# Start-up of the expert loop on the tensor engine: order of the first row transposes, weight-address preparation and filler matmuls

A Trainium2 kernel in raw Bass, reviewed for correctness before it was run.

## The reference

~~~python
import numpy as np
import jax
import jax.numpy as jnp
def _softmax(x, axis=-1):
    return jax.nn.softmax(x, axis=axis)
def _gelu(x):
    return jax.nn.gelu(x, approximate=True)
def _silu(x):
    return jax.nn.silu(x)
def _sigmoid(x):
    return jax.nn.sigmoid(x)
def _layernorm(x, axis=-1, eps=1e-05):
    m = jnp.mean(x, axis=axis, keepdims=True)
    v = jnp.var(x, axis=axis, keepdims=True)
    return (x - m) / jnp.sqrt(v + eps)
def _scatter_add(tgt, idx, src, axis=0):
    return tgt.at[idx].add(src)
def _segment_sum(src, seg, n):
    return jax.ops.segment_sum(src, seg, n)
kernel_name = 'mk_vit_tower_d1_tok_img768_r4_a660a4'
def setup_inputs(seed: int=0):
    np.random.seed(seed)
    _w = jnp.asarray
    def _rec_inputs():
        import jax
        import jax.numpy as jnp
        _rk = jax.random.key(seed)
        x = -0.00016672 + 0.999947 * jax.random.normal(jax.random.fold_in(_rk, 1), (64, 3, 96, 96), jnp.float32)
        return x
    x = _rec_inputs()
    def _L0_tok_setup():
        import jax, jax.numpy as jnp
        import numpy as np
        P = 16
        EMBED_DIM = 192
        key = jax.random.key(seed)
        k1, k2 = jax.random.split(key)
        x = jax.random.normal(k1, (64, 3, 96, 96), dtype=jnp.float32)
        W = jax.random.normal(k2, (3 * P * P, EMBED_DIM), dtype=jnp.float32) * (1.0 / np.sqrt(3 * P * P))
        return {'x': x, 'W': W}
    _L0_tok_all = _L0_tok_setup()
    _L0_tok_in = {k: v for k, v in _L0_tok_all.items() if k in ('W',)}
    del _L0_tok_all
    def _L0_attn_setup():
        import jax, jax.numpy as jnp
        import numpy as np
        import math
        N_EMBED = 192
        N_HEAD = 12
        BLOCK_SIZE = 512
        B, T = (4, 512)
        key = jax.random.key(seed)
        ks = jax.random.split(key, 5)
        x = jax.random.normal(ks[0], (B, T, N_EMBED), dtype=jnp.float32)
        s = 1.0 / math.sqrt(N_EMBED)
        W_attn = jax.random.uniform(ks[1], (3 * N_EMBED, N_EMBED), minval=-s, maxval=s, dtype=jnp.float32)
        b_attn = jax.random.uniform(ks[2], (3 * N_EMBED,), minval=-s, maxval=s, dtype=jnp.float32)
        W_o = jax.random.uniform(ks[3], (N_EMBED, N_EMBED), minval=-s, maxval=s, dtype=jnp.float32)
        b_o = jax.random.uniform(ks[4], (N_EMBED,), minval=-s, maxval=s, dtype=jnp.float32)
        return {'x': x, 'W_attn': W_attn, 'b_attn': b_attn, 'W_o': W_o, 'b_o': b_o}
    _L0_attn_all = _L0_attn_setup()
    _L0_attn_in = {k: v for k, v in _L0_attn_all.items() if k in ('W_attn', 'b_attn', 'W_o', 'b_o')}
    del _L0_attn_all
    def _L0_ffn_setup():
        import jax, jax.numpy as jnp
        import numpy as np
        E, C, F, K = (8, 192, 768, 2)
        key = jax.random.key(seed)
        k0, k1, k2, k3 = jax.random.split(key, 4)
        B, T = (8, 512)
        return {'x': jax.random.normal(k0, (B, T, C), jnp.float32), 'router_w': jax.random.normal(k1, (E, C), jnp.float32) * 0.02, 'w1': jax.random.normal(k2, (E, C, F), jnp.float32) * 0.02, 'b1': jnp.zeros((E, F), jnp.float32), 'w2': jax.random.normal(k3, (E, F, C), jnp.float32) * 0.02, 'b2': jnp.zeros((E, C), jnp.float32)}
    _L0_ffn_all = _L0_ffn_setup()
    _L0_ffn_in = {k: v for k, v in _L0_ffn_all.items() if k in ('router_w', 'w1', 'b1', 'w2', 'b2')}
    del _L0_ffn_all
    return {'x': x, 'L0_tok_W': _L0_tok_in['W'], 'L0_attn_W_attn': _L0_attn_in['W_attn'], 'L0_attn_b_attn': _L0_attn_in['b_attn'], 'L0_attn_W_o': _L0_attn_in['W_o'], 'L0_attn_b_o': _L0_attn_in['b_o'], 'L0_ffn_router_w': _L0_ffn_in['router_w'], 'L0_ffn_w1': _L0_ffn_in['w1'], 'L0_ffn_b1': _L0_ffn_in['b1'], 'L0_ffn_w2': _L0_ffn_in['w2'], 'L0_ffn_b2': _L0_ffn_in['b2']}
def reference(x, L0_tok_W, L0_attn_W_attn, L0_attn_b_attn, L0_attn_W_o, L0_attn_b_o, L0_ffn_router_w, L0_ffn_w1, L0_ffn_b1, L0_ffn_w2, L0_ffn_b2):
    import jax
    import jax.numpy as jnp
    def _L0_tok_ref(x, W):
        import jax, jax.numpy as jnp
        import numpy as np
        P = 16
        EMBED_DIM = 192
        B, C, H, Wd = x.shape
        xp = x.reshape(B, C, H // P, P, Wd // P, P)
        xp = jnp.transpose(xp, (0, 2, 4, 3, 5, 1))
        xp = xp.reshape(B, H // P * (Wd // P), P * P * C)
        return jnp.einsum('bnd,de->bne', xp, W)
    def _L0_attn_ref(x, W_attn, b_attn, W_o, b_o):
        import jax, jax.numpy as jnp
        import numpy as np
        import math
        N_EMBED = 192
        N_HEAD = 12
        BLOCK_SIZE = 512
        B, T = (4, 512)
        Bsz, Tlen, C = x.shape
        hd = C // N_HEAD
        qkv = x @ W_attn.T + b_attn
        q, k, v = jnp.split(qkv, 3, axis=2)
        q = q.reshape(Bsz, Tlen, N_HEAD, hd).transpose(0, 2, 1, 3)
        k = k.reshape(Bsz, Tlen, N_HEAD, hd).transpose(0, 2, 1, 3)
        v = v.reshape(Bsz, Tlen, N_HEAD, hd).transpose(0, 2, 1, 3)
        att = jnp.einsum('bhqd,bhkd->bhqk', q, k) * (1.0 / math.sqrt(hd))
        causal = jnp.tril(jnp.ones((Tlen, Tlen), dtype=bool))
        att = jnp.where(causal[None, None], att, -jnp.inf)
        att = jax.nn.softmax(att, axis=-1)
        y = jnp.einsum('bhqk,bhkd->bhqd', att, v)
        y = y.transpose(0, 2, 1, 3).reshape(Bsz, Tlen, C)
        return y @ W_o.T + b_o
    def _L0_ffn_ref(x, router_w, w1, b1, w2, b2):
        import jax, jax.numpy as jnp
        import numpy as np
        E, C, F, K = (8, 192, 768, 2)
        B, T, Cc = x.shape
        flat = x.reshape(-1, Cc)
        logits = flat @ router_w.T
        probs = jax.nn.softmax(logits.astype(jnp.float32), axis=-1)
        top_w, top_i = jax.lax.top_k(probs, K)
        top_w = (top_w / top_w.sum(-1, keepdims=True)).astype(x.dtype)
        out = jnp.zeros_like(flat)
        for e in range(E):
            w_e = jnp.sum(top_w * (top_i == e), axis=-1)[:, None]
            h = jax.nn.gelu(flat @ w1[e] + b1[e], approximate=False)
            out = out + w_e * (h @ w2[e] + b2[e])
        return out.reshape(B, T, Cc)
    h = _L0_tok_ref(x, L0_tok_W)
    h = h + _L0_attn_ref(_layernorm(h, axis=-1), L0_attn_W_attn, L0_attn_b_attn, L0_attn_W_o, L0_attn_b_o)
    h = h + _L0_ffn_ref(_layernorm(h, axis=-1), L0_ffn_router_w, L0_ffn_w1, L0_ffn_b1, L0_ffn_w2, L0_ffn_b2)
    return h
_drawn_inputs = setup_inputs
def setup_inputs(seed=0):
    import zlib
    import numpy as np
    out = dict(_drawn_inputs(seed))
    spreads = {'L0_ffn_b1': (0.0, 0.374), 'L0_ffn_b2': (0.0, 0.1)}
    factors = {}
    for name, (base, spread) in spreads.items():
        noise = np.random.default_rng([zlib.crc32(name.encode()), seed]).standard_normal(out[name].shape)
        drawn = base * np.exp(spread * noise) if base else spread * noise
        out[name] = jnp.asarray(drawn.astype(out[name].dtype))
    for name, factor in factors.items():
        out[name] = (out[name] * factor).astype(out[name].dtype)
    return out
~~~

## The kernel before

This version passed the check below.

Parts that the change does not touch are left out, as marked.

~~~python
from contextlib import ExitStack
import numpy as np
import concourse.bass as bass
from concourse import mybir
F32 = mybir.dt.float32
F16 = mybir.dt.float16
BF16 = mybir.dt.bfloat16
U32 = mybir.dt.uint32
ALU = mybir.AluOpType
ACT = mybir.ActivationFunctionType
AX = mybir.AxisListType
B, CIN, IMG, PATCH = 64, 3, 96, 16
SIDE = IMG // PATCH
T = SIDE * SIDE
C, HEADS = 192, 12
HD = C // HEADS
E, F = 8, 768
DTOK = CIN * PATCH * PATCH
KT = DTOK // 128
TI = 3
TT = TI * T
NT = -(-B // TI)
HC = C // 2
HCP = 112
CA, CB = 128, C - 128
CX = CB + 2
HH = HEADS // 2
GH = 3
NG = HEADS // GH
KEYS = GH * T
GC = GH * HD
VD = HD + 1
VG = NG * VD
WQKV = 2 * C + GH * VG
FC = F // 128
LAST = B * T - (NT - 1) * TT
TOPK = 2
ST_ = 128
NS = TOPK * B * T // ST_ + E - 1
GAP, SECOND, ROW = C, C + 1, C + 2
SPARE = NS * ST_
HALF = NT // 2
BLANK = HALF * TT
S_X, S_W = 2.0 ** 8, 2.0 ** 10
S_XW = S_X * S_W
S_Q, S_V, S_P, S_G = 2.0 ** 6, 2.0 ** 8, 2.0 ** 12, 2.0 ** 6
EPS = 1e-5
PRODUCTS = [(0, 0), (0, 1), (1, 0)]
LAST_COLUMN = 2 * 127
LOW_A = C + CB
BLOCKS = (0, LOW_A, CA)
HIGH_A, LOWER_A, BOTH_B, HIGH_B_ONES = range(4)
UP_PRODUCTS = [(0, 0, HIGH_A), (0, 0, LOWER_A), (1, 0, HIGH_A), (0, 1, BOTH_B), (1, 1, HIGH_B_ONES)]
ROUTER_PRODUCTS = UP_PRODUCTS[:4] + [(1, 1, BOTH_B)]
AHEAD = 3
XBUF = 3
WTOK_PIECES = 3
FETCHED = 7
# ... lines 59 to 61 left out
def build(nc, xt, wtok, wqkv, wo, wr, b1, w1, w2, idf, idh, selq, causal, kmask, eid,
# ... lines 63 to 65 left out
    with ctx:
        def sb(name, shape, dt=F32):
            return ctx.enter_context(nc.sbuf_tensor(name, shape, dt))
        def sem(name):
            return ctx.enter_context(nc.semaphore(name))
        HS = sb("H", [128, NT * C])
        H = HS[0:TT, :]
        XRING, VRING, XSLOTS, WSLOTS = 4, 4, 8, 3
        XN = sb("XN", [HC + 1, XRING * 4 * TT], F16)
        W1 = [sb(f"W1{p}", [128, E * 2 * F], F16) for p in "hl"]
        B1 = [sb(f"B1{p}", [E, F], F16) for p in "hl"]
        W2E = FC * C + C
        W2 = [sb(f"W2{p}", [128, E * W2E], F16) for p in "hl"]
        ST = sb("ST", [TT, 2 * NT * 6])
        MEAN, VAR, DM, LNV, HV, RS = [sb(n, [TT, 2 * NT]) for n in ("MEAN", "VAR", "DM", "LNV", "HV", "RS")]
        SCALE = sb("SCALE", [128, 1])
        EPSV = sb("EPSV", [TT, 1])
        ONE = sb("ONE", [2, 128], F16)
        IDF = sb("IDF", [128, 128])
        IDH = sb("IDH", [128, 128], F16)
        SELQ = sb("SELQ", [T, 128], BF16)
        CAUS = sb("CAUS", [T, T], BF16)
        KM = sb("KM", [HC, 2])
        EID = sb("EID", [TT, E])
        WA = [sb(f"WA{p}", [HC + 1, 2 * WQKV], F16) for p in "hl"]
        WO = [sb(f"WO{p}", [HC + 1, 2 * C], F16) for p in "hl"]
        WR = [sb(f"WR{p}", [128, 2 * E], F16) for p in "hl"]
        WSTG = sb("WSTG", [128, WSLOTS * F])
        XW = KT * TT
        REG = sb("REG", [128, max((4 + XBUF) * XW, NT * ROW)])
        XHL = REG[:, 4 * XW:(4 + XBUF) * XW].bitcast(F16)
        XS = [REG[:, n * XW:(n + 1) * XW] for n in range(4)]
        XS += [W1[1][:, 2 * (E * F - n * XW):2 * (E * F - (n - 1) * XW)].bitcast(F32) for n in range(XSLOTS - 4, 0, -1)]
        RB = REG[0:TT, 0:NT * ROW]
        RBH = RB.bitcast(F16)
        KROW = 2 * 2 * TT
        KBR = sb("KBR", [128, 1500])
        KB = KBR[0:HC, 0:2 * KROW]
        WT = [W2[0][:, E * W2E - (2 - p) * KT * C:E * W2E - (1 - p) * KT * C] for p in range(2)]
# ... lines 105 to 108 left out
        YO = [after(C) for _ in range(2)]
        BEFORE = after(64).bitcast(F16)[0:TT]
        ONES = after(64).bitcast(F16)[0:TT]
        IOTA = after(64).bitcast(F16)[0:TT]
        TILENO, CODE, SPAREROW, REAL = after(NS), after(TOPK * NT)[0:TT], after(NS), after(1)[0:TT]
        EXPF, EXPI = after(NS), after(NS).bitcast(mybir.dt.int32)
        CNTI = after(E).bitcast(mybir.dt.int32)
        CUM = [after(2 * E) for _ in range(2)]
        START = after(E)
        ISFIRST, UPPER, UNUSED, TWICE, GATE = [after(NS) for _ in range(5)]
        SOURCE, TARGET = [after(NS).bitcast(U32) for _ in range(2)]
        JUNK2 = after(1)[0:1]
        UNITY = after(1)[0:TT]
        DW = TI * (TT + T)
        PTR = sb("PTR", [128, 2 * NG * DW])
        PT = [PTR[0:KEYS, p * NG * DW:(p + 1) * NG * DW].bitcast(F16) for p in range(2)]
        SMALL = [(wtok, WT, 128, KT * C), (wqkv, WA, HC + 1, 2 * WQKV), (wo, WO, HC + 1, 2 * C), (wr, WR, 128, 2 * E),
                 (b1, B1, E, F)]
        RAW, LANDED, at = [], [], E * W2E
        for src, _, rows, cols in SMALL:
            raw = W2[1][:, at - 2 * cols:at].bitcast(F32)
            RAW.append(raw[0:rows, :])
            LANDED.append(raw[0:src.shape[0], :])
            at -= 2 * cols
        G = PTR[:, 0:2 * F]
        GP = [PTR[:, (2 + p) * F:(3 + p) * F].bitcast(F16) for p in range(2)]
        XRS = 4
        XR = [REG[:, 6 * 2 * C + n * ROW:6 * 2 * C + (n + 1) * ROW] for n in range(XRS)]
# ... lines 137 to 141 left out
        XF = [sb(f"XF{n}", [TT, 2 * C]) for n in (1, 2)]
        XP = sb("XP", [TT, 2 * 2 * C], F16)
        QM = sb("QM", [HC, 2 * 2 * DW])
        VP = sb("VP", [TT, VRING * GH * 2 * VG], F16)
        VB = sb("VB", [KEYS, VRING * TI * GH * 2 * VG], F16)
        LG = sb("LG", [TT, NT * E])
        MX = sb("MX", [TT, 2 * HEADS])
        PR = sb("PR", [TT, 2 * HEADS * T])
        RD = sb("RD", [TT, 2 * HEADS])
        YF = sb("YF", [TT, 2 * C])
        YT = sb("YT", [128, 2 * 4 * ST_], F16)
        XT = sb("XT", [128, 2 * 3 * TT], F16)
        OH = WSTG[0:TT, 0:TOPK * NT * E]
        OWN = WSTG[0:TT, TOPK * NT * E:2 * TOPK * NT * E]
        SLOTS = WSTG[0:TT, 4 * NT * E:5 * NT * E]
        CHOSEN = WSTG[0:TT, 5 * NT * E:5 * NT * E + NT * E // 2].bitcast(F16)
        SAME, REST = PR[:, 0:NT * E], PR[:, NT * E:2 * NT * E]
        PASSED = WSTG[:, 6 * NT * E:6 * NT * E + NS * (E - 1)]
        RT = PR[:, 2 * NT * E:2 * NT * E + 8 * NT]
        SLOTF, HIGH, LOW, SLOTI, BITS = [PR[:, 2 * NT * E + (8 + 2 * n) * NT:2 * NT * E + (10 + 2 * n) * NT] for n in range(5)]
        SLOTI, BITS = SLOTI.bitcast(U32), BITS.bitcast(U32)
        HSTEP = NS + 1
        APART = VB[0:TT, TOPK * NT * HSTEP:TOPK * NT * HSTEP + 18 * ST_]
        AT_LOW = PTR[0:TT, 0:TOPK * NT * ST_ // 2].bitcast(F16)
        AT_HIGH = VB[0:TT, 0:TOPK * NT * HSTEP]
        PSA = ctx.enter_context(nc.psum_tensor("PSA", [128, 8 * 512], F32))
        def bank(n, rows, cols, dt=F32):
            v = PSA[0:rows, n * 512:(n + 1) * 512]
            return (v.bitcast(dt) if dt != F32 else v)[:, 0:cols]
        const_in, consts_set = sem("const_in"), sem("consts_set")
# ... lines 172 to 203 left out
        CONSTS = [(IDF, idf), (IDH, idh), (SELQ, selq), (CAUS, causal), (KM, kmask), (EID, eid)]
        LATER = [(REAL, real), (BEFORE, before), (TILENO, tileno), (IOTA, iota), (CODE, codes), (SPAREROW, spare)]
        CHOICE, GATES, COUNTED = 14, 18, 14
        FILLS = 10
        V_IN = 16 * TI * GH
        RELOADS = 6
# ... lines 210 to 255 left out
        PIECES = 2 * E
        PROJ, ROUT = 208, 448
# ... lines 258 to 265 left out
        FIRST_NORM, GROUP = 8, 4
        PAIRED = NT - 6
        PAIRS = [(t, t + 1) for t in range(PAIRED, NT, 2)]
        SMALL_AT, CONSTS_AT = {6: 1, 7: 2, 8: 3, 9: 4}, 10
        EMBEDDED = {11: -6, 13: -5, 15: -4, 17: -3, 19: -2, 21: -1}
        def has(t):
            return 0 <= t < NT
        def norm2_at(i):
            return [t for t in (i - 6, i - 5) if 0 <= t < PAIRED and i == t + 5 + (t % GROUP == 0)]
        def norm2_upto(i):
            return sum(len(norm2_at(j - 1)) for j in range(i + 1))
        def group_end(t):
            return has(t) and (t % GROUP == GROUP - 1 or t == NT - 1)
        def group(t):
            return 2 + t // GROUP
        NORMS = [(0, FIRST_NORM), (FIRST_NORM, NT)]
# ... lines 282 to 284 left out
        def down_biases(p, row):
            return W2[p][row:row + 1, :].rearrange("p (e c) -> p e c", e=E)[:, :, FC * C:]
        PARTS = [(0, 13), (13, 26), (26, TOPK * NT)]
        def at_low(a, b):
# ... lines 289 to 298 left out
        def _(sp):
# ... lines 300 to 343 left out
            for i in range(-2, NT):
                for n in pieces(i - 1):
                    if n + WSLOTS < 2 * PIECES:
                        weights(n + WSLOTS)
                if has(i + 2) and i % 2 == 0:
                    values_in(i + 2)
            def residual_out(a, b):
# ... lines 351 to 387 left out
        def _(gp):
# ... lines 389 to 444 left out
            def gather_rows(s):
                need(gp, xr_mm, s - XRS + 1)
                need(gp, gate_done, s - XRS + 1)
                gp.indirect_dma_start(out=XR[s % XRS], out_offset=None, in_=xrows,
                                      in_offset=bass.IndirectOffsetOnAxis(ap=SOURCE[:, s:s + 1], axis=0)).then_inc(rows_in[s % XRS], 16)
            def store_rows(s):
                gp.wait_ge(y_done, s + 1)
                gp.indirect_dma_start(out=yrows, out_offset=bass.IndirectOffsetOnAxis(ap=TARGET[:, s:s + 1], axis=0),
                                      in_=YO[s % 2], in_offset=None).then_inc(y_stored[s % 2], 16)
            gp.wait_ge(rows_stored, 16 * 5)
            gp.wait_ge(table, 1)
# ... lines 456 to 632 left out
        def _(dve):
# ... lines 634 to 650 left out
            def variances(n):
# ... lines 652 to 659 left out
                dve.wait_ge(mv_done, 9 * n + 3)
                nc.vector.tensor_scalar(mean, mean, 0.5, None, ALU.mult).then_inc(mv_done, 1)
                nc.vector.scalar_tensor_tensor(dm, dm, 0.25 * C, dm, ALU.mult, ALU.mult).then_inc(mv_done, 1)
                dve.wait_ge(mv_done, 9 * n + 5)
# ... lines 664 to 730 left out
            def piece_lo(n):
                to, at, raw = piece(n)
                dve.wait_ge(w_hi, n + 1)
                rows, cols = CB if n < PIECES and n % 2 else 128, raw.shape[1]
                low(to[1][0:rows, at:at + cols], raw[0:rows], S_W, to[0][0:rows, at:at + cols]).then_inc(w_lo, 1)
            def step(i):
                if has(i):
# ... lines 738 to 845 left out
            last = CHOSEN[:, (NT - 1) * E:NT * E]
            nc.vector.tensor_scalar(last, last, REAL[:, 0:1], None, ALU.mult).then_inc(route, 1)
            carry = RB.rearrange("p (t c) -> p t c", c=ROW)
            dve.wait_ge(gap_exp, 1)
# ... lines 850 to 857 left out
            dve.wait_ge(ones_set, 3)
            nc.vector.tensor_scalar(CNTI, bank(7, ST_, E), float(ST_ - 1), None, ALU.add).then_inc(count, 1)
            dve.wait_ge(count, 1)
            nc.vector.tensor_scalar(CNTI, CNTI, 7, None, ALU.logical_shift_right).then_inc(count, 1)
            dve.wait_ge(count, 2)
            nc.vector.tensor_copy(CUM[0][:, E:2 * E], CNTI).then_inc(count, 1)
# ... lines 864 to 868 left out
            cum = CUM[1]
            nc.vector.tensor_scalar(START, cum[:, E - 1:2 * E - 1], float(ST_), None, ALU.mult).then_inc(count, 1)
            dve.wait_ge(rank_mm, 2)
            dve.wait_ge(count, 7)
# ... lines 873 to 881 left out
            dve.wait_ge(count, 11)
            nc.vector.tensor_scalar(BITS, SLOTI, 7, None, ALU.logical_shift_right).then_inc(count, 1)
            dve.wait_ge(count, 12)
            nc.vector.tensor_copy(HIGH, BITS).then_inc(count, 1)
# ... lines 886 to 908 left out
            found, first = bank(5, ST_, NS), bank(4, ST_, NS)
            nc.vector.tensor_scalar(SOURCE, found, float(BLANK), None, ALU.add).then_inc(table, 1)
            nc.vector.tensor_scalar(ISFIRST, first, 0.0, None, ALU.not_equal).then_inc(table, 1)
            nc.vector.scalar_tensor_tensor(UNUSED, found, 0.0, SPAREROW, ALU.is_equal, ALU.mult).then_inc(table, 1)
            nc.vector.tensor_scalar(UPPER, found, 0.0, -2.0, ALU.is_gt, ALU.mult).then_inc(table, 1)
# ... lines 914 to 919 left out
            dve.wait_ge(table, 7)
            nc.vector.tensor_scalar(TARGET, TWICE, 2.0 * BLANK + 1, None, ALU.add).then_inc(table, 1)
            def rows_out(s):
                u = s % 2
# ... lines 924 to 936 left out
            def gated(s):
                dve.wait_ge(down_mm, s + 1)
                dve.wait_ge(gate_done, s + 1)
                need(dve, y_stored[s % 2], 16 * (s // 2))
                nc.vector.tensor_scalar(YO[s % 2], bank(4 + s % 2, ST_, C), GATE[:, s:s + 1], None, ALU.mult).then_inc(y_done, 1)
            rows_out(0)
            rows_out(1)
# ... lines 944 to 963 left out
        def _(pe):
            def embed(t):
# ... lines 966 to 968 left out
                for k in range(KT):
                    if t == 0 and k % (KT // WTOK_PIECES) == 0:
                        pe.wait_ge(wtok_lo, k // (KT // WTOK_PIECES) + 1)
                    for a, b in PRODUCTS:
# ... lines 973 to 1040 left out
                need(pe, yf_done, t)
                need(pe, h2_done, t - 1)
                need(pe, lg_done, min(norm2_upto(t), PAIRED - 1))
                for g in range(NG):
                    n = 0
                    o = bank(6, 128, HEADS * VD)[:, g * GH * VD:(g + 1) * GH * VD].rearrange("p (h d) -> p h d", h=GH)
                    for b in range(TI):
                        for p, q in PRODUCTS:
                            at = (t % 2 * NG + g) * DW + b * TT
                            ins = nc.tensor.matmul(o, PT[p][:, at:at + 128], value_blocks(t)[:, b, :, q, g, :],
                                                   start=n == 0, stop=n == 3 * TI - 1)
                            n += 1
                ins.then_inc(o_mm, 1)
            def transpose_y(t):
                need(pe, yf_done, t + 1)
                need(pe, ytl_done, t)
                need(pe, n1_done, upto(t + 5))
                need(pe, n2_done, norm2_upto(t + 1))
                y = two(YF, t, C)
                for n in range(2):
                    ins = nc.tensor.transpose(y_transposed()[:, n, :], y[:, n * HC:(n + 1) * HC], IDF[0:TT, 0:TT])
                ins.then_inc(yt_mm, 1)
            def project(t):
                need(pe, ytl_done, t + 1)
                need(pe, h2_done, t)
                need(pe, yf_done, t + 1)
                need(pe, lg_done, min(norm2_upto(t + 1), PAIRED - 1))
                n = 0
                for c in range(2):
                    for a, b in PRODUCTS:
                        at = t % 2 * 4 * ST_ + (2 * a + c) * ST_
                        ins = nc.tensor.matmul(bank(project_bank(t), TT, 512)[:, PROJ:PROJ + C], YT[0:HC + 1, at:at + TT], WO[b][:, c * C:(c + 1) * C], start=n == 0, stop=n == 5)
                        n += 1
                ins.then_inc(op_mm, 1)
            def pair_transpose(t):
                if t == PAIRS[2][0]:
                    pe.wait_ge(last_lo, 2)
                else:
                    pe.wait_ge(n2_lo, 2 * (t + 2))
                pe.wait_ge(qh_done, NT)
                pe.wait_ge(kh_done, 2 * NT)
                pe.wait_ge(sub_done, NT)
                if t == PAIRS[2][0]:
                    pe.wait_ge(n2_done, PAIRS[1][0])
                for m in range(2):
                    for n, at in enumerate(BLOCKS):
                        ins = nc.tensor.transpose(bank(pair_bank(t), 128, 6 * TT, F16)[:, (3 * m + n) * TT:(3 * m + n + 1) * TT],
                                                  rows2(t + m, at, 128), IDH[0:TT, 0:TT])
                ins.then_inc(n2_mm, 2)
            def pair_router(t):
                pe.wait_ge(n2_done, t + 2)
                pe.wait_ge(lg_done, t)
                for m in range(2):
                    for k, (a, c, n) in enumerate(ROUTER_PRODUCTS):
                        ins = nc.tensor.matmul(bank(router_bank(t), TT, 512)[:, ROUT + m * E:ROUT + (m + 1) * E],
                                               pair_xt(t)[:, (3 * m + n) * TT:(3 * m + n + 1) * TT],
                                               WR[a][:, c * E:(c + 1) * E], start=k == 0, stop=k == len(ROUTER_PRODUCTS) - 1)
                ins.then_inc(r_mm, 2)
            def router(i, t, second=0):
                need(pe, n2_done, t + 1)
                need(pe, lg_done, t - second)
                if t < PAIRED - 1:
                    need(pe, h2_done, upto(i - 1))
                    need(pe, yf_done, upto(i))
                else:
                    pe.wait_ge(sub_done, NT)
                for k, (a, c, n) in enumerate(ROUTER_PRODUCTS):
                    ins = nc.tensor.matmul(bank(router_bank(t), TT, 512)[:, ROUT + second * E:ROUT + (second + 1) * E], two(XT, t, 3 * TT)[:, n * TT:(n + 1) * TT],
                                           WR[a][:, c * E:(c + 1) * E], start=k == 0, stop=k == len(ROUTER_PRODUCTS) - 1)
                ins.then_inc(r_mm, 1)
            def unread(n):
                for _ in range(n):
                    nc.tensor.matmul(bank(1, 128, 512), W1[0][:, 0:128], W1[0][:, 0:512], start=True, stop=True)
            def step(i):
                late = i == NT - 2
                if late:
                    pe.wait_ge(w_hi, PIECES)
                    need(pe, vl_done, NT)
                scores(i)
                if has(i - 2):
                    project(i - 2)
                if has(i - 1):
                    outputs(i - 1)
                if has(i + 3):
                    v(i + 3)
                for n, t in enumerate(norm2_at(i - 1)):
                    if late:
                        unread(2)
                    norm2_transpose(i, t, n)
                if has(i + 2):
                    qk(i + 2, (0, 1))
                if late:
                    unread(3)
                transpose_probs(i)
                if has(i + 2):
                    qk(i + 2, (2, 3))
                for n, t in enumerate(norm2_at(i - 1)):
                    if late:
                        unread(2)
                    router(i, t, n)
                if has(i + 4):
                    norm1_transpose(i + 4)
                if has(i - 1):
                    transpose_y(i - 1)
            def early(i):
                if has(i + 3):
                    v(i + 3)
                if has(i + 2):
                    qk(i + 2, (0, 1))
                    qk(i + 2, (2, 3))
                if has(i + 4):
                    norm1_transpose(i + 4)
            for t in range(NT):
                embed(t)
                if t == CONSTS_AT:
                    pe.wait_ge(const_in, 16 * len(CONSTS))
                    pe.wait_ge(small_lo, len(SMALL) - 1)
                    pe.wait_ge(consts_set, FILLS)
                if t in EMBEDDED:
                    early(EMBEDDED[t])
            for i in range(NT - 1):
                step(i)
            scores(NT - 1)
            project(NT - 3)
            outputs(NT - 2)
            norm2_transpose(NT - 1, PAIRED - 1)
            unread(1)
            transpose_probs(NT - 1)
            transpose_y(NT - 2)
            router(NT - 1, PAIRED - 1)
            unread(3)
            outputs(NT - 1)
            project(NT - 2)
            unread(2)
            transpose_y(NT - 1)
            unread(3)
            project(NT - 1)
            unread(11)
            pair_transpose(PAIRS[0][0])
            unread(6)
            pair_router(PAIRS[0][0])
            pair_transpose(PAIRS[1][0])
            unread(1)
            pair_transpose(PAIRS[2][0])
            pair_router(PAIRS[1][0])
            unread(3)
            pair_router(PAIRS[2][0])
            unread(18)
            pe.wait_ge(route, CHOICE)
            pe.wait_ge(ones_set, 1)
            pe.wait_ge(later_in, 16 * len(LATER))
            pe.wait_ge(n1_done, NT)
            pe.wait_ge(h2_done, NT)
            for t in range(NT):
                ins = nc.tensor.matmul(bank(7, ST_, E), ONES, CHOSEN[:, t * E:(t + 1) * E], start=t == 0, stop=t == NT - 1)
            ins.then_inc(rank_mm, 1)
            nc.tensor.matmul(bank(6, TT, NT * E), BEFORE[:, 0:TT], CHOSEN, start=True, stop=False)
            for d in range(1, NT):
                ins = nc.tensor.matmul(bank(6, TT, NT * E)[:, d * E:NT * E], ONES[:, 0:TT], CHOSEN[:, 0:(NT - d) * E], start=False, stop=d == NT - 1)
            ins.then_inc(rank_mm, 1)
            unread(28)
            def placed(n, to, start, stop):
                rows = TT if n % NT < NT - 1 else LAST
                return nc.tensor.matmul(bank(to, ST_, NS), AT_LOW[0:rows, n * ST_:(n + 1) * ST_],
                                        AT_HIGH[0:rows, n * HSTEP:n * HSTEP + NS], start=start, stop=stop)
            for p, (a, b) in enumerate(PARTS):
                unread((4, 10, 0)[p])
                if p < 2:
                    pe.wait_ge(low_placed, p + 1)
                else:
                    pe.wait_ge(apart, b - a + 1)
                pe.wait_ge(coded, p + 1)
                for n in range(a, b):
                    ins = placed(n, 5, n == 0, n == TOPK * NT - 1)
                for n in range(a, min(b, NT)):
                    placed(n, 4, n == 0, n == NT - 1)
            ins.then_inc(table_mm, 1)
            def transpose_rows(s):
                pe.wait_ge(rows_in[s % XRS], 16 * (s // XRS + 1))
                need(pe, xt_done, 2 * s - 2)
                x = XR[s % XRS].bitcast(F16)
                for n, at in enumerate(BLOCKS):
                    ins = nc.tensor.transpose(bank(6 + s % 2, 128, 3 * ST_, F16)[:, n * ST_:(n + 1) * ST_], x[:, at:at + 128], IDH[:, :])
                ins.then_inc(xr_mm, 1)
            def w1_at(e, f):
                rows = {(0, 0): 128, (1, 0): 128, (0, 1): 128, (1, 1): CX}
                return {(p, c): W1[p][0:n, ds(e * (2 * F) + (c * F + f * 128), 128)] for (p, c), n in rows.items()}
            def w2_at(e, f):
                if f == FC:
                    return [W2[0][0:2, ds(e * W2E + FC * C, C)]]
                return [W2[p][:, ds(e * W2E + f * C, C)] for p in range(2)]
            def address(ap, skip):
                start = nc.lookup_mloc(ap.tensor).addr + skip
                nc.lower_val(ap.offset * 2 + start, [mybir.EngineType.PE])
            def up_addresses(e, f):
                for ap in w1_at(e, f).values():
                    address(ap, LAST_COLUMN)
            def down_addresses(e, f):
                for ap in w2_at(e, f):
                    address(ap, 0)
            def up(s, u, e, below):
                pe.wait_ge(xt_done, 2 * s + 2)
                need(pe, gelu_done, s - 1)
                for f in range(FC):
                    w = f % (FC // 2) * ST_
                    weights = w1_at(e, f)
                    for k, (a, c, n) in enumerate(UP_PRODUCTS):
                        at = (u * 4 + n) * ST_
                        rows = CX if n == HIGH_B_ONES else 128
                        ins = nc.tensor.matmul(bank(2 * u + f // (FC // 2), 128, FC // 2 * ST_)[:, w:w + ST_],
                                               weights[a, c], YT[0:rows, at:at + ST_], start=k == 0, stop=k == len(UP_PRODUCTS) - 1)
                    if below is not None:
                        down_addresses(below, f)
                if below is not None:
                    down_addresses(below, FC)
                ins.then_inc(up_mm, 1)
            def down(s, u, e, ahead):
                pe.wait_ge(gl_done, s + 1)
                need(pe, y_done, s - 1)
                for f in range(FC):
                    weights = w2_at(e, f)
                    for a, b in PRODUCTS:
                        at = (u * FC + f) * ST_
                        nc.tensor.matmul(bank(4 + u, ST_, C), GP[a][:, at:at + ST_], weights[b],
                                         start=(f, a, b) == (0, 0, 0), stop=False)
                    if ahead is not None:
                        up_addresses(ahead, f)
                ins = nc.tensor.matmul(bank(4 + u, ST_, C), ONE[:, :], w2_at(e, FC)[0], start=False, stop=True)
                ins.then_inc(down_mm, 1)
            def experts(s, n):
                return nc.values_load_multi_w_load_instructions(EXPI[0:1, ds(s, n)], [mybir.EngineType.PE],
                                                                min_val=0, max_val=E - 1,
                                                                skip_runtime_bounds_check_because="the table counts E - 1 comparisons")[1]
            pe.wait_ge(chosen, 3)
            pe.wait_ge(bias_in, 16 * 3)
            pe.wait_ge(ones_set, 5)
            expert = {}
            def load_experts(s, n):
                expert.update(zip(range(s, s + n), experts(s, n)))
            load_experts(0, AHEAD)
            unread(14)
            transpose_rows(0)
            transpose_rows(1)
            for s in range(2):
                for f in range(FC):
                    up_addresses(expert[s], f)
                up(s, s, expert[s], None)
                transpose_rows(s + 2)
            for f in range(FC):
                up_addresses(expert[2], f)
            for s in range(NS):
                u = s % 2
                if s + 2 < NS:
                    up(s + 2, u, expert[s + 2], expert[s])
                if s + AHEAD < NS:
                    load_experts(s + AHEAD, 1)
                if s + 4 < NS:
                    transpose_rows(s + 4)
                down(s, u, expert[s], expert[s + 3] if s + 3 < NS else None)
def kernel(**inputs):
    import ml_dtypes
    import concourse.bacc as bacc
    from concourse.bass_utils import run_bass_kernel_spmd
    def arr(name):
        return np.asarray(inputs[name])
    def ones_row(w, bias):
        cols = w.shape[1]
        r = np.zeros((HCP, 2, cols), w.dtype)
        r[0:HC] = w.reshape(2, HC, cols).transpose(1, 0, 2)
        r[HC, 1] = bias
        return r.reshape(HCP, 2 * cols)
    def blocks(w):
        return np.stack([w[0:CA], np.concatenate([w[CA:], w[CA:]])], 1)
    x = arr("x").reshape(B, CIN, SIDE, PATCH, SIDE, PATCH).transpose(0, 2, 4, 3, 5, 1).reshape(B * T, DTOK)
    xp = np.zeros((NT * TT, DTOK), x.dtype)
    xp[0:B * T] = x
    w1 = arr("L0_ffn_w1")
    w1p = np.stack([blocks(w1[e]) for e in range(E)], 1)
    w2 = arr("L0_ffn_w2")
    w2p = np.zeros((128, E, FC + 1, C), w2.dtype)
    w2p[:, :, 0:FC] = w2.reshape(E, FC, 128, C).transpose(2, 0, 1, 3)
    w2p[0, :, FC] = arr("L0_ffn_b2")
    order = np.full(WQKV, 3 * C)
    slots_of = np.arange(C).reshape(3, 2, 2, HD).transpose(1, 0, 2, 3).reshape(C)
    order[0:2 * C] = np.concatenate([slots_of, C + slots_of])
    order[2 * C:].reshape(GH, NG, VD)[:, :, 0:HD] = 2 * C + np.arange(C).reshape(NG, GH, HD).transpose(1, 0, 2)
    wqkv = np.concatenate([arr("L0_attn_W_attn"), np.zeros((1, C), np.float32)])[order]
    bqkv = np.append(arr("L0_attn_b_attn"), np.float32(1 / S_V))[order]
    tok = np.arange(TT)
    data = {
        "xt": xp.reshape(NT, TT, KT, 128).transpose(0, 3, 2, 1).reshape(NT, 128, KT * TT),
        "wtok": arr("L0_tok_W").reshape(KT, 128, C).transpose(1, 0, 2).reshape(128, KT * C),
        "wqkv": ones_row(wqkv.T, bqkv),
        "wo": ones_row(arr("L0_attn_W_o").T, arr("L0_attn_b_o")),
        "wr": blocks(arr("L0_ffn_router_w").T).reshape(128, 2 * E),
        "b1": arr("L0_ffn_b1"),
        "w1": w1p.reshape(128, E * 2 * F),
        "w2": w2p.reshape(128, E * (FC + 1) * C),
        "idf": np.eye(128, dtype=np.float32),
        "idh": np.eye(128, dtype=np.float16),
        "selq": np.pad(np.arange(T)[:, None] == tok[None, :] % T, ((0, 0), (0, 128 - TT))).astype(ml_dtypes.bfloat16),
        "causal": np.where(np.arange(T)[:, None] >= np.arange(T)[None, :], 0.0, -1e30).astype(ml_dtypes.bfloat16),
        "kmask": np.where(np.arange(HC)[:, None] // HD % 2 == np.arange(2), S_Q / S_XW, 0.0).astype(np.float32),
        "before": (tok[:, None] < np.arange(128)[None, :]).astype(np.float16),
        "tileno": np.tile(np.arange(NS), (ST_, 1)).astype(np.float32),
        "iota": np.tile(np.arange(128), (TT, 1)).astype(np.float16),
        "codes": np.tile(np.where(np.arange(NT) < HALF, np.arange(NT) * TT - BLANK, (np.arange(NT) - HALF) * TT + 1), TOPK)[None, :].repeat(TT, 0).astype(np.float32) + tok[:, None].astype(np.float32),
        "spare": (np.arange(NS)[None, :] * ST_ + np.arange(ST_)[:, None] + TOPK * NT * TT - 2 * BLANK - 1).astype(np.float32),
        "blank": np.zeros((1, ROW), np.float32),
        "real": (tok[:, None] < LAST).astype(np.float32),
        "eid": np.tile(E - np.arange(E), (TT, 1)).astype(np.float32),
    }
    nc = bacc.Bacc("TRN2", target_bir_lowering=False, num_devices=1)
    arrays, args = {}, []
    for name in ("eid", "before", "tileno", "iota", "codes", "spare", "real", "blank"):
        data[name] = data.pop(name)
    for name, a in data.items():
        arrays[name] = np.ascontiguousarray(a)
        args.append(nc.dram_tensor(name, a.shape, mybir.dt.from_np(a.dtype), kind="ExternalInput").ap())
    args.append(nc.dram_tensor("hrows", (NT * TT, C), F32, kind="Internal").ap())
    args.append(nc.dram_tensor("xrows", (NT * TT + 1, ROW), F32, kind="Internal").ap())
    args.append(nc.dram_tensor("yrows", (TOPK * NT * TT + SPARE, C), F32, kind="Internal").ap())
    args.append(nc.dram_tensor("out", (B * T, C), F32, kind="ExternalOutput").ap())
    build(nc, *args)
    r = run_bass_kernel_spmd(nc, [arrays], core_ids=[0])
    return np.asarray(r.results[0]["out"]).reshape(B, T, C)
~~~

## The change

The change shortens the prologue of the expert phase on the tensor engine. Address registers for the first expert's up weights are computed behind filler matmuls, and those for the second and third experts are computed between the matmuls of `up(0)` and `up(1)`, as the steady loop already does inside `down`. The transposes of row tile 1 move into the middle of `up(0)`, so the first up projection need not wait for the second gather before it starts. The filler matmuls are redistributed to keep the array busy through the remaining waits.

~~~diff
--- before.py
+++ after.py
@@ -1237,9 +1237,9 @@
                     address(ap, LAST_COLUMN)
             def down_addresses(e, f):
                 for ap in w2_at(e, f):
                     address(ap, 0)
-            def up(s, u, e, below):
+            def up(s, u, e, below, ahead=None, rows=None):
                 pe.wait_ge(xt_done, 2 * s + 2)
                 need(pe, gelu_done, s - 1)
                 for f in range(FC):
                     w = f % (FC // 2) * ST_
@@ -1250,8 +1250,12 @@
                         ins = nc.tensor.matmul(bank(2 * u + f // (FC // 2), 128, FC // 2 * ST_)[:, w:w + ST_],
                                                weights[a, c], YT[0:rows, at:at + ST_], start=k == 0, stop=k == len(UP_PRODUCTS) - 1)
                     if below is not None:
                         down_addresses(below, f)
+                    if ahead is not None:
+                        up_addresses(ahead, f)
+                    if rows is not None and f == FC // 2:
+                        transpose_rows(rows)
                 if below is not None:
                     down_addresses(below, FC)
                 ins.then_inc(up_mm, 1)
             def down(s, u, e, ahead):
@@ -1277,18 +1281,18 @@
             expert = {}
             def load_experts(s, n):
                 expert.update(zip(range(s, s + n), experts(s, n)))
             load_experts(0, AHEAD)
-            unread(14)
+            unread(6)
+            for f in range(FC):
+                up_addresses(expert[0], f)
+            unread(9)
             transpose_rows(0)
-            transpose_rows(1)
-            for s in range(2):
-                for f in range(FC):
-                    up_addresses(expert[s], f)
-                up(s, s, expert[s], None)
-                transpose_rows(s + 2)
-            for f in range(FC):
-                up_addresses(expert[2], f)
+            unread(3)
+            up(0, 0, expert[0], None, expert[1], 1)
+            transpose_rows(2)
+            up(1, 1, expert[1], None, expert[2])
+            transpose_rows(3)
             for s in range(NS):
                 u = s % 2
                 if s + 2 < NS:
                     up(s + 2, u, expert[s + 2], expert[s])
~~~

## The check

The check is the build for the chip, then a run in the instruction-level simulator with its race detector on. The run must end, and the outputs must be finite and agree with the reference within bounds. The ways it can end:

A. it passes
B. a data race: two accesses to the same memory (SBUF, PSUM or DRAM) that nothing orders, a PSUM bank conflict among them
C. a semaphore race: a wait that different increments can meet, or an increment or clear that is not ordered with a wait and can change what the wait sees
D. deadlock or hang: instructions wait on each other for ever, whether the build finds the cycle, the simulator stops, or the run times out
E. NaN or inf turns up in an output or on the way
F. wrong values: finite, but they differ from the reference by more than the check allows
G. a read of memory that was never written or still holds another tile's data, or an access out of bounds
H. the build refuses the kernel: no space, an operand or instruction that the hardware rules do not allow, or a check of the builder such as low-precision accumulation
I. the chip stops the program with an error

## The review, before the run

Only the PE stream changes. The risks are a different order of `xr_mm`, a bank touched at a new time, the placement of a semaphore increment, and registers that live longer.

**Order of the transposes.** The old order was T0, T1, up(0), T2, up(1), T3. The new order is T0, up(0) with T1 after f = 3 (`f == FC // 2`, FC = 6), T2, up(1), T3. `xr_mm` still counts 1, 2, 3, 4 for tiles 0 to 3, so every consumer that waits for s + 1 sees the same tile.

**Deadlock.**
- `up(0)` waits for `xt_done` >= 2, which tile 0 alone supplies. `need(pe, gelu_done, -1)` asks for nothing.
- T1 waits for `rows_in[1]` >= 16. `gather_rows(1)` has `xr_mm` and `gate_done` thresholds of -2, so that gather depends on no `transpose_rows` on PE.
- DVE runs `rows_out(0)` and then `rows_out(1)`. The second may now wait until the middle of `up(0)`, but nothing in `up(0)` after T1 waits on DVE.
- T2 needs `xt_done` >= 2, which already holds. `up(1)` and T3 need 4, supplied by tile 1. `gather_rows(4)` and `gather_rows(5)` need `xr_mm` 1 and 2, which still come. No cycle is visible.

**Semaphore ambiguity.** If two engines share `xt_done`, a wait for 2 could in principle be met by increments belonging to tile 1. Tile 1 is now transposed only after the wait for 2 has passed, so the change narrows that possibility.

**PSUM banks.**
- T1 writes bank 7 and T0 and T2 write bank 6, while `up(0)` writes banks 0 and 1.
- Bank 7's earlier reader is the count on DVE. It stays ordered by the unchanged `pe.wait_ge(chosen, 3)` ahead of all this.
- T2 overwrites bank 6 after `xt_done` >= 2, and T3 overwrites bank 7 after `xt_done` >= 4. Both have the same guard as before.
- `unread(3)` now follows T0 and writes bank 1. It precedes `up(0)` on the same in-order engine, and the first gelu read follows `up_mm`. No visible code gives another engine bank 1 here.

**Accumulation groups.** The Trainium skill's PSUM page says a starting matmul clears the written bits of its whole bank over the quadrants it writes. T1 falls between f = 3's closing matmul and f = 4's start, in another bank, so no open group is disturbed.

**The increment of `up`.** `transpose_rows` has its own local `ins`, so `ins.then_inc(up_mm, 1)` in `up` still lands on the last matmul of f = 5. T1 is issued earlier than that, so `up_mm` >= 1 still implies T1, as it did before.

**Arguments.** `up(0, 0, expert[0], None, expert[1], 1)` gives below None, ahead expert 1, rows 1. `up(1, 1, expert[1], None, expert[2])` prepares expert 2, which is what `up(2, ...)` at loop trip s = 0 needs. `load_experts(0, AHEAD)` has defined all three. T2 and T3 are each issued once, and the loop begins with tile 4.

**Registers.** This place deserves the least trust. `up(0)` holds 24 addresses of expert 0, uses 4 per f and gains 4 per f, so it stays at about 24, plus three expert values. In the steady loop `down` starts with 13 down addresses, uses 2 per f and gains 4 per f, and ends at 25 plus three expert values. The new peak does not exceed one that already builds. A missed cached address would only be computed again.

**Buffers and numerics.** YT halves are chosen by u, with `xt_done` waits of 2 and 4 unchanged. XR slots 0 to 3 are distinct on first use. The weights, products, scales and order of accumulation within each group are unchanged. The filler grows from 14 to 18 matmuls, reads the same initialised part of W1 and has no consumer.

The hidden bodies of `rows_out` and the ACT stream are the remaining doubt. A wait there for two transposes before tile 0 is finished would hang, but the visible per-tile thresholds suggest otherwise.

Chances: A 93%, B 2%, C 1%, D 1.5%, E 0.3%, F 0.7%, G 0.4%, H 1%, I 0.1%.

Forecast: A.

## The result

The version deadlocked.

~~~text
DeadlockException: Deadlock detected!
simulate(): machine quiescent with 13 timeline(s) still parked — deadlock:
  core 0 I-1797: parked on SemWait { wait: SyncWait { sync_type: semaphore, id: 198, ant_name: Some("up_mm"), wait_mode: sem_ge_imm, wait_value: Some(1), wait_reg: None }, receive_overhead_ns: 8 }
  core 0 I-1799: parked on DeviceAcquire { device: Engine { engine: Activation, component: WAIT_STAGE }, role: OTHER, parts: DeviceParts { mask: 65535, mode: 0 } }
  core 0 I-1801: parked on DeviceAcquire { device: Engine { engine: Activation, component: WAIT_STAGE }, role: OTHER, parts: DeviceParts { mask: 65535, mode: 0 } }
  core 0 I-1803: parked on DeviceAcquire { device: Engine { engine: Activation, component: WAIT_STAGE }, role: OTHER, parts: DeviceParts { mask: 65535, mode: 0 } }
  core 0 I-1805: parked on DeviceAcquire { device: Engine { engine: Activation, component: WAIT_STAGE }, role: OTHER, parts: DeviceParts { mask: 65535, mode: 0 } }
  core 0 I-2965: parked on SemWait { wait: SyncWait { sync_type: semaphore, id: 196, ant_name: Some("xr_mm"), wait_mode: sem_ge_imm, wait_value: Some(2), wait_reg: None }, receive_overhead_ns: 7 }
  core 0 I-2966: parked on DeviceAcquire { device: Engine { engine: DVE, component: WAIT_STAGE }, role: OTHER, parts: DeviceParts { mask: 65535, mode: 0 } }
  core 0 I-2968: parked on DeviceAcquire { device: Engine { engine: DVE, component: WAIT_STAGE }, role: OTHER, parts: DeviceParts { mask: 65535, mode: 0 } }
  core 0 I-2970: parked on DeviceAcquire { device: Engine { engine: DVE, component: WAIT_STAGE }, role: OTHER, parts: DeviceParts { mask: 65535, mode: 0 } }
  core 0 I-2972: parked on DeviceAcquire { device: Engine { engine: DVE, component: WAIT_STAGE }, role: OTHER, parts: DeviceParts { mask: 65535, mode: 0 } }
  core 0 I-307: parked on SemWait { wait: SyncWait { sync_type: semaphore, id: 203, ant_name: Some("y_done"), wait_mode: sem_ge_imm, wait_value: Some(4), wait_reg: None }, receive_overhead_ns: 0 }
  core 0 I-602: parked on SemWait { wait: SyncWait { sync_type: semaphore, id: 196, ant_name: Some("xr_mm"), wait_mode: sem_ge_imm, wait_value: Some(2), wait_reg: None }, receive_overhead_ns: 8 }
  core 0 I-7568: parked on SemWait { wait: SyncWait { sync_type: semaphore, id: 193, ant_name: Some("rows_in2"), wait_mode: sem_ge_imm, wait_value: Some(272), wait_reg: None }, receive_overhead_ns: 12 }
  Core 0: PE waits for PL, PL waits for PE.
[cut]
~~~

## The repair

A later version passed the same check. Against the failing version:

~~~diff
--- before.py
+++ after.py
@@ -1232,35 +1232,35 @@
             def address(ap, skip):
                 start = nc.lookup_mloc(ap.tensor).addr + skip
                 nc.lower_val(ap.offset * 2 + start, [mybir.EngineType.PE])
             def up_addresses(e, f):
                 for ap in w1_at(e, f).values():
                     address(ap, LAST_COLUMN)
             def down_addresses(e, f):
                 for ap in w2_at(e, f):
                     address(ap, 0)
-            def up(s, u, e, below, ahead=None, rows=None):
+            def up(s, u, e, below, ahead=None, between=None):
                 pe.wait_ge(xt_done, 2 * s + 2)
                 need(pe, gelu_done, s - 1)
                 for f in range(FC):
                     w = f % (FC // 2) * ST_
                     weights = w1_at(e, f)
                     for k, (a, c, n) in enumerate(UP_PRODUCTS):
                         at = (u * 4 + n) * ST_
                         rows = CX if n == HIGH_B_ONES else 128
                         ins = nc.tensor.matmul(bank(2 * u + f // (FC // 2), 128, FC // 2 * ST_)[:, w:w + ST_],
                                                weights[a, c], YT[0:rows, at:at + ST_], start=k == 0, stop=k == len(UP_PRODUCTS) - 1)
                     if below is not None:
                         down_addresses(below, f)
                     if ahead is not None:
                         up_addresses(ahead, f)
-                    if rows is not None and f == FC // 2:
-                        transpose_rows(rows)
+                    if between is not None and f == FC // 2:
+                        transpose_rows(between)
                 if below is not None:
                     down_addresses(below, FC)
                 ins.then_inc(up_mm, 1)
             def down(s, u, e, ahead):
                 pe.wait_ge(gl_done, s + 1)
                 need(pe, y_done, s - 1)
                 for f in range(FC):
                     weights = w2_at(e, f)
                     for a, b in PRODUCTS:
~~~

## Which parts matter

Each of these was run through the same check:

- only the part of the repair at lines 1241 to 1241 (from `def up(s, u, e, below, ahead=None, rows=None):`) of the failing version: deadlocked, as before

## Why

The fault is a name used twice inside `up`. The change adds a parameter `rows=None`, meant to name the row tile to transpose in the middle of the projection. The inner loop of `up` already assigns that name for another purpose: `rows = CX if n == HIGH_B_ONES else 128`, the height of the matmul's operand. A Python function has one local `rows`, so the loop overwrites the argument.

`UP_PRODUCTS` ends with `(1, 1, HIGH_B_ONES)`, so after every pass over k the name holds `CX`. With C = 192 and CA = 128, CB = 64 and CX = 66. At f = 3 the new test `if rows is not None and f == FC // 2:` is therefore true in every call. The code issues `transpose_rows(66)`, whatever the caller passed.

`transpose_rows(66)` starts with `pe.wait_ge(rows_in[s % XRS], 16 * (s // XRS + 1))`. With XRS = 4 that is `rows_in[2]` against 16 * (16 + 1) = 272, exactly the wait on `rows_in2` at I-7568.

The wait cannot be met. NS = 2 * 64 * 36 / 128 + 8 - 1 = 43, and `SOURCE` has NS columns, so the last gather on slot 2 that the table can serve is tile 42. Tiles 2, 6, ..., 42 are eleven gathers, or 176. The loop that issues them is left out.

The order on PE is: `transpose_rows(0)`, `unread(3)`, then the first call of `up`. Its groups f = 0 to 3 are issued, and then comes the impossible wait. Only one transpose has been counted in `xr_mm`. Every later transpose, and the increment of `up_mm` after f = 5, stands behind that wait.

The other parked instructions follow from this:
- `up_mm` >= 1 has instructions of the Activation engine queued behind it.
- One `xr_mm` >= 2 has DVE instructions behind it, which fits `rows_out(1)`.
- The other `xr_mm` >= 2 has the value that `gather_rows(5)` asks for, 5 - 4 + 1.

The last line shown, "PE waits for PL, PL waits for PE", describes this pair. PE stands before a wait that gathers feed, and the gather queue needs a transpose that lies after that wait on PE. Breaking that cycle alone would not help, because 272 is out of reach.

The repair renames the parameter to `between` in the signature, in the test and in `transpose_rows(between)`. The inner `rows` then only sizes `YT[0:rows, at:at + ST_]`. `up(0, ...)` transposes tile 1 once, and calls that pass nothing transpose nothing. This is a cure, not a silencing.

Changing the signature alone deadlocked as before. That fits the explanation: the test still read the local `rows`, which the loop had set to 66. The working part is the test and the argument below it. They need the renamed parameter to exist, and so go together; those two lines without the signature were not run.

The moved address preparation, the new filler counts and the order of the first transposes are untouched by the repair and passed with it.

The evidence does not settle which instruction I-307, waiting for `y_done` >= 4, belongs to. The tail of the message is cut.

## On a chip

The same program would hang on the chip: PE would wait for 272 on a semaphore that eleven gathers of 16 can raise only to 176. This rests on the code's arithmetic, with the gather loop left out, and on the Trainium skill's "Debugging Trainium Hangs", which lists unsatisfiable semaphore waits among the causes of a hang.

## The review in hindsight

The review chose A at 93%. The step that went wrong is "gives below None, ahead expert 1, rows 1." It assumed that the parameter still held 1 at f = 3 and still held None in the calls that omit it. The assignment `rows = CX if n == HIGH_B_ONES else 128` stands in `up` in the printed kernel, between the two hunks of the diff that touch that function. The diff itself also showed a clue: the context line `YT[0:rows, at:at + ST_]` uses the name of the new parameter as an operand height.

The review did look at name scope for one variable, writing "`transpose_rows` has its own local `ins`", but not for the new ones. The deadlock section traced T1 with `rows_in[1]` >= 16, a wait that `transpose_rows` never puts into the PE stream of this version. Following `rows` through one pass of the k loop gives 66, and `transpose_rows(66)` gives a wait of 272 against a table of 43 tiles.

Register pressure was named as the place of least trust and played no part. The reasoning on order, banks and counts fits the intended program, which passed after the rename.

## What to carry to other kernels

When a change adds a parameter to a builder function, search the whole body for assignments to that name, including lines the diff does not print. A loop that reassigns it before the test can turn an optional branch into one taken at every call. Work out a semaphore threshold from the value a variable holds where the wait is issued, and compare it with the most its producers can deliver.
